# A change to a kernel

A Trainium2 kernel in Tile. Each change is traced through the code before it is run; then its result is given, and at the end why.

## The inputs

From the reference program:

~~~python
kernel_name = 'mk_gnn_resnorm_d4_gnn_r32_69cb88'
~~~

The reference program's inputs, by name, type and shape:

~~~text
x: float32 [3125, 128]
src: int32 [103125]
dst: int32 [103125]
edge_weight: float32 [103125]
L0_gnn_weight: float32 [128, 128]
L0_gnn_b: float32 [128]
L1_gnn_W: float32 [128, 128]
L1_gnn_att_src: float32 [4, 32]
L1_gnn_att_dst: float32 [4, 32]
L1_gnn_gat_bias: float32 [128]
L1_gnn_skip_W: float32 [128, 128]
L1_gnn_skip_b: float32 [128]
L1_gnn_ln_g: float32 [128]
L1_gnn_ln_b: float32 [128]
L2_gnn_Wq: float32 [128, 128]
L2_gnn_Wk: float32 [128, 128]
L2_gnn_Wv: float32 [128, 128]
L2_gnn_Wo: float32 [128, 128]
L3_gnn_w1_l: float32 [128, 256]
L3_gnn_w1_r: float32 [128, 256]
L3_gnn_b1: float32 [256]
L3_gnn_w2_l: float32 [256, 128]
L3_gnn_w2_r: float32 [256, 128]
L3_gnn_b2: float32 [128]
~~~

## The kernel

This version passes the check below. Parts that the changes do not touch are left out, as marked.

~~~python
from contextlib import ExitStack
import concourse.bass as bass
from concourse import mybir
from concourse.masks import make_identity
from concourse._compat import with_exitstack
F32 = mybir.dt.float32
BF16 = mybir.dt.bfloat16
F16 = mybir.dt.float16
F32R = mybir.dt.float32r
I32 = mybir.dt.int32
AF = mybir.ActivationFunctionType
OP = mybir.AluOpType
AX = mybir.AxisListType
PSUM = bass.MemoryType.PSUM
P = 128
N = 3125
NB = 25
NP = NB * P
NF = N // P
NR = N - NF * P
E = 103125
# ... lines 22 to 28 left out
H, C = 4, 32
# ... lines 30 to 34 left out
):
    nc = tc.nc
    cst = ctx.enter_context(tc.tile_pool(name="cst", bufs=1))
# ... lines 38 to 41 left out
    ident = cst.tile([P, P], F32, name="ident")
# ... lines 43 to 55 left out
    def after_all(d, those):
        for e in those:
            info = mybir.DependencyInfo(mybir.DependencyClass.Sync, mybir.DependencyReason.DATA)
            tc.add_manual_dep(d.ins, e.ins.name, info, reason="additions to the table")
    with ExitStack() as st:
        ep = st.enter_context(tc.tile_pool(name="ep", bufs=1))
# ... lines 62 to 70 left out
        rest = E - full
# ... lines 72 to 102 left out
        g_row = row("g_row", l1_g, P)
        b_row = row("b_row", l1_b, P)
# ... lines 105 to 159 left out
    def copy(o, i):
        evac[0] ^= 1
        if evac[0]:
            nc.scalar.copy(o, i)
        else:
            nc.vector.tensor_copy(o, i)
    def transposed(ps, o, i):
        for b0, n in GB:
# ... lines 168 to 172 left out
        for b0, n in GB:
# ... lines 174 to 181 left out
        for b0, n in GB:
# ... lines 183 to 191 left out
    def layer_norm(o, i):
        with tc.tile_pool(name="ln", bufs=1) as lp:
            bs = lp.tile([P, NB, 6], F32, name="bs")
            mv = lp.tile([P, NB, 2], F32, name="mv")
# ... lines 196 to 199 left out
            sd = lp.tile([P, NB], F32, name="sd")
# ... lines 201 to 205 left out
    with ExitStack() as st:
        fp = st.enter_context(tc.tile_pool(name="fp0", bufs=1))
        cp = st.enter_context(tc.tile_pool(name="cp0", bufs=2))
        ps = st.enter_context(tc.tile_pool(name="ps0", bufs=1, space=PSUM))
        ap = st.enter_context(tc.tile_pool(name="ap0", bufs=1, space=PSUM))
        xT = fp.tile([P, NP], F32, name="xT")
# ... lines 212 to 228 left out
    with ExitStack() as st:
        lp = st.enter_context(tc.tile_pool(name="lp1", bufs=1))
        asr = lp.tile([P, H, NP], F32, name="asr")
        adc = lp.tile([P, NB, H], F32, name="adc")
        with tc.tile_pool(name="fp1", bufs=1) as fp, tc.tile_pool(name="ps1", bufs=4, space=PSUM) as ps:
            xT = fp.tile([P, NP], F32, name="xT")
# ... lines 235 to 250 left out
        cp = st.enter_context(tc.tile_pool(name="cp1", bufs=2))
        sp = st.enter_context(tc.tile_pool(name="sp1", bufs=3))
        ps = st.enter_context(tc.tile_pool(name="ps1b", bufs=4, space=PSUM))
# ... lines 254 to 320 left out
    with ExitStack() as st:
        lp = st.enter_context(tc.tile_pool(name="lp2", bufs=1))
        qT = lp.tile([P, NP], F32, name="qT")
        kT = lp.tile([P, NP], F32, name="kT")
        with tc.tile_pool(name="fp2", bufs=1) as fp, tc.tile_pool(name="ps2", bufs=4, space=PSUM) as ps:
            xT = fp.tile([P, NP], F32, name="xT")
# ... lines 327 to 332 left out
        cp = st.enter_context(tc.tile_pool(name="cp2", bufs=2))
        sp = st.enter_context(tc.tile_pool(name="sp2", bufs=3))
        ps = st.enter_context(tc.tile_pool(name="ps2b", bufs=3, space=PSUM))
        ss = st.enter_context(tc.tile_pool(name="ss2", bufs=3, space=PSUM))
        ap = st.enter_context(tc.tile_pool(name="ap2", bufs=2, space=PSUM))
        for i in range(NB):
# ... lines 339 to 357 left out
            nc.vector.reciprocal(z, z)
            acc = ap.tile([P, 512], F32, name="acc")
            ct = cp.tile([P, NB, P], F32, name="ct")
            for b0, n in GB:
                tr = ps.tile([P, 512], F32, name="tr")
                for k in range(n):
                    nc.tensor.transpose(tr[:, k * P : (k + 1) * P], cc[:, (b0 + k) * P : (b0 + k + 1) * P], ident)
                copy(ct[:, b0 : b0 + n, :].rearrange("p b d -> p (b d)"), tr[:, : n * P])
            nc.sync.dma_start(ctd[:, :, i * P : (i + 1) * P].rearrange("b p d -> p b d"), ct)
            for b0, n in GB:
                tr = ps.tile([P, 512], F32, name="tr")
                for k in range(n):
                    nc.tensor.transpose(tr[:, k * P : (k + 1) * P], t[:, (b0 + k) * P : (b0 + k + 1) * P], ident)
                eT = sp.tile([P, 512], F32, name="eT")
# ... lines 372 to 378 left out
    with ExitStack() as st:
        fp = st.enter_context(tc.tile_pool(name="fp3", bufs=1))
        cp = st.enter_context(tc.tile_pool(name="cp3", bufs=3))
        ps = st.enter_context(tc.tile_pool(name="ps3", bufs=1, space=PSUM))
        ap = st.enter_context(tc.tile_pool(name="ap3", bufs=1, space=PSUM))
        rdeg = fp.tile([P, NB], F32, name="rdeg")
        nc.vector.tensor_scalar(rdeg, deg, 1.0, None, OP.max)
        nc.vector.reciprocal(rdeg, rdeg)
        rdr = fp.tile([P, NP], F32, name="rdr")
        for b0, n in GB:
            t = ps.tile([P, 512], F32, name="tr")
            for k in range(n):
                nc.tensor.transpose(t[:, k * P : (k + 1) * P], rdeg[:, b0 + k : b0 + k + 1].to_broadcast([P, P]), ident)
            copy(rdr[:, b0 * P : (b0 + n) * P], t[:, : n * P])
        def mean(o, i):
            acc = ap.tile([P, len(CH), 512], F32, name="acc")
            for b in range(NB):
                ct = cp.tile([P, NP], F32, name="ct")
                nc.sync.dma_start(ct, ctd[b])
                for k, (c, n) in enumerate(CH):
                    nc.tensor.matmul(acc[:, k, :n], i[:, b, :], ct[:, c : c + n], start=(b == 0), stop=(b == NB - 1))
            for k, (c, n) in enumerate(CH):
                nc.vector.tensor_tensor(o[:, c : c + n], acc[:, k, :n], rdr[:, c : c + n], OP.mult)
        xT = fp.tile([P, NP], F32, name="xT")
        transposed(ps, xT, x)
        aT = fp.tile([P, NP], F32, name="aT")
        mean(aT, x)
        uT = fp.tile([P, 2, NP], F32, name="uT")
        for f in range(2):
            for c, n in CH:
                t = ps.tile([P, 512], F32, name="tr")
                nc.tensor.matmul(t[:, :n], w1l[:, f * P : (f + 1) * P], aT[:, c : c + n], start=True, stop=False)
                nc.tensor.matmul(t[:, :n], w1r[:, f * P : (f + 1) * P], xT[:, c : c + n], start=False, stop=True)
                nc.scalar.activation(uT[:, f, c : c + n], t[:, :n], AF.Relu, bias=b1[:, f : f + 1])
        for b0, n in GB:
# ... lines 414 to 421 left out
        vT = fp.tile([P, NP], F32, name="vT")
# ... lines 423 to 434 left out
ER = 816
# ... lines 436 to 453 left out
QG = [(0, 12), (12, 13)]
GN = 13
LN = N - (NB - 1) * P
GT = [(0, 4), (4, 4), (8, 4), (12, 4), (16, 4), (20, 2), (22, 2), (24, 1)]
NE = N + 1
CN = [(c, min(512, NE - c)) for c in range(0, NE, 512)]
# ... lines 460 to 465 left out
):
    nc = tc.nc
    cst = ctx.enter_context(tc.tile_pool(name="f_cst", bufs=1))
# ... lines 469 to 472 left out
    ident = cst.tile([P, P], F32, name="f_ident")
    make_identity(nc, ident)
    ident_b = cst.tile([P, P], BF16, name="ident_b")
    nc.vector.tensor_copy(ident_b, ident)
    ones = cst.tile([P, P], F32, name="ones")
    nc.vector.memset(ones, 1.0)
# ... lines 479 to 484 left out
    def copy(o, i):
        rr[0] ^= 1
        if rr[0]:
            nc.scalar.copy(o, i)
        else:
            nc.vector.tensor_copy(o, i)
    def load(name, ap, shape):
        t = cst.tile(shape, F32, name=name)
        with tc.issue_after(x_load.ins):
# ... lines 494 to 499 left out
    def split3(pool, o, i, shape, name, room=None):
        nc.scalar.copy(o(0), i)
        t = pool.tile(room or shape, F32, name=name + "1")[:, 0 : shape[1]]
        nc.vector.tensor_tensor(t, i, o(0), OP.subtract)
        nc.scalar.copy(o(1), t)
        nc.vector.tensor_tensor(t, t, o(1), OP.subtract)
# ... lines 506 to 508 left out
    zero = ctx.enter_context(ExitStack())
    zps = zero.enter_context(tc.tile_pool(name="f_zps", bufs=1, space=PSUM))
    front = ctx.enter_context(ExitStack())
    kp = front.enter_context(tc.tile_pool(name="kp", bufs=2))
    op_ = front.enter_context(tc.tile_pool(name="f_oh", bufs=2))
    of_ = front.enter_context(tc.tile_pool(name="f_of", bufs=4))
    ep = front.enter_context(tc.tile_pool(name="f_ep", bufs=1))
    three = ctx.enter_context(ExitStack())
# ... lines 517 to 521 left out
    with ExitStack() as st:
# ... lines 523 to 527 left out
        rest = E - full * ER
        for t, v, pad, eng in ((dst_i, dst, 8000, nc.sync), (src_i, src, 0, nc.scalar), (w_f, ew, 0, nc.sync)):
# ... lines 530 to 533 left out
            eng.dma_start(t[full : full + 1, 0:rest], v[full * ER : E].rearrange("(p k) -> p k", p=1))
# ... lines 535 to 548 left out
        nc.vector.tensor_copy(diff[:, 0:1], ident[:, 0:1])
        nc.vector.tensor_tensor(diff[:, 1:], ident[:, 1:], ident[:, 0 : P - 1], OP.subtract)
# ... lines 551 to 577 left out
        nc.vector.tensor_tensor(less, wr[:, :, 0:RR], thr[:, :, None].to_broadcast([P, NG, RR]), OP.is_lt)
        cnt = ea.tile([P, NG], F32, name="cnt")
        nc.vector.tensor_reduce(cnt, less, AX.X, OP.add)
        nc.vector.tensor_tensor(cnt, cnt, wr[:, :, RR], OP.add)
        nc.vector.tensor_scalar(cnt, cnt, 1.0, 0.0, OP.subtract, OP.max)
# ... lines 583 to 585 left out
    for g in range(NG):
# ... lines 587 to 591 left out
        egs.append(eg)
    nc.gpsimd.memset(x[:, NF, :], 0.0)
    with tc.issue_after(td_store.ins):
        x_load = nc.sync.dma_start(x[:, 0:NF, :], x_in[0 : NF * P, :].rearrange("(b p) d -> p b d", p=P))
    nc.sync.dma_start(x[0:NR, NF, :], x_in[NF * P : N, :])
    def columns_of(g):
        eg = egs[g]
        kic = ep.tile([P, EW], F32, name="kic")
        nc.vector.tensor_scalar(
            kic.rearrange("p (a k) -> p a k", k=16), eg[:, :, 0, :], thr[:, g : g + 1], None, OP.subtract
# ... lines 602 to 608 left out
    def keys_of(kid, kic, wei):
# ... lines 610 to 615 left out
        for h in range(2):
            nc.tensor.transpose(t[:, h, :], kid[:, h * P : (h + 1) * P], ident)
            nc.tensor.transpose(t[:, 2 + h, :], kic[:, h * P : (h + 1) * P], ident)
        nc.scalar.copy(k_, t)
        t = cps.tile([P, 4, P], F32, name="t", tag="cw")
        for h in range(2):
            nc.tensor.transpose(t[:, h, :], wei[:, h * P : (h + 1) * P], ident)
        nc.scalar.activation(w_, t[:, 0:2, :], AF.Copy, scale=WS)
        def each(i, h):
            return i[:, h, :].rearrange("p (b w) -> p b w", w=BW)
        def pairs(i, h):
            return each(i, h)[:, :, :, None].to_broadcast([P, P // BW, BW, 2])
# ... lines 628 to 632 left out
        for h in range(2):
            nc.vector.tensor_tensor(each(wt, h), each(w_, h), w2[0][:, :, h, :, 0], OP.subtract)
# ... lines 635 to 637 left out
    def in_two(w_):
# ... lines 639 to 641 left out
        nc.gpsimd.tensor_scalar(u, u, WS, None, OP.subtract)
        nc.gpsimd.tensor_tensor(u, u, w_, OP.subtract)
# ... lines 644 to 657 left out
    g_row = row("f_g_row", l1_g, P)
    b_row = row("f_b_row", l1_b, P)
    att = cst.tile([P, 2 * H], F32, name="f_att")
    nc.gpsimd.memset(att, 0.0)
    for s, a in enumerate((l1_as, l1_ad)):
        for h in range(H):
            with tc.issue_after(x_load.ins):
# ... lines 665 to 680 left out
    for i in range(NL * WN, NP, 10):
        with tc.issue_after(x_load.ins):
            nc.sync.dma_start(wd[i : i + 10, :].rearrange("i k -> (i k)").rearrange("(p k) -> p k", p=P), none)
    def products_of_weights():
        nc.gpsimd.tensor_tensor(both, gb_row, sb_row, OP.add)
        tw = {}
        for name, w in (("l1", l1_wt), ("q", wqt), ("k", wkt), ("v", wvt)):
            t = zps.tile([P, P], F32, name="trw", tag="acc3")
            nc.tensor.transpose(t, w, ident)
# ... lines 690 to 700 left out
    def xw_of(b0, n):
        t = zps.tile([P, 512], F32, name="trx", tag="acc0")
        for k in range(n):
            nc.tensor.transpose(t[:, k * P : (k + 1) * P], x[:, b0 + k, :], ident)
        xT = ep.tile([P, 512], F32, name="f_xTb")
        nc.scalar.copy(xT[:, : n * P], t[:, : n * P])
        t = zps.tile([P, 512], F32, name="trx", tag="acc2")
        for k in range(n):
            nc.tensor.matmul(t[:, k * P : (k + 1) * P], xT[:, k * P : (k + 1) * P], l0_wt, start=True, stop=True)
# ... lines 710 to 712 left out
    def layer_norm(lp, o, i, blocks, scalar=False):
        b0, n = blocks
        bs = lp.tile([P, n, 6], F32, name="bs")
        mv = lp.tile([P, n, 2], F32, name="mv")
        for b in range(n):
            nc.vector.bn_stats(bs[:, b, :], i[:, b0 + b, :])
        for b in range(n):
            nc.vector.bn_aggr(mv[:, b, :], bs[:, b, :])
        sd = lp.tile([P, n], F32, name="sd")
        nc.vector.tensor_scalar(sd, mv[:, :, 1], EPS, None, OP.add)
        nc.scalar.activation(sd, sd, AF.Sqrt)
        nc.vector.reciprocal(sd, sd)
        if scalar:
            ms = lp.tile([P, n], F32, name="ms")
            nc.vector.scalar_tensor_tensor(ms, mv[:, :, 0], -1.0, sd, OP.mult, OP.mult)
            for b in range(n):
                nc.scalar.activation(
                    o[:, b0 + b, :], i[:, b0 + b, :], AF.Identity, bias=ms[:, b : b + 1], scale=sd[:, b : b + 1]
                )
            return
        for b in range(n):
            nc.vector.tensor_scalar(o[:, b0 + b, :], i[:, b0 + b, :], mv[:, b, 0:1], sd[:, b : b + 1], OP.subtract, OP.mult)
    def bias0(acc, n):
        for j in range(n):
            nc.tensor.matmul(acc[:, j, :], ones, l0_br, start=(j == 0), stop=False, skip_group_check=True)
    def adds0(pool, i, accs, blocks):
        b0, n = blocks
        steps = []
        for h in range(0, n, 10):
# ... lines 742 to 746 left out
            for j in range(h, h + m):
                steps.append(lambda j=j, a=cw[:, j - h, :]: nc.tensor.matmul(
# ... lines 749 to 751 left out
        return steps
# ... lines 753 to 762 left out
    sp = front.enter_context(tc.tile_pool(name="f_stg", bufs=2))
    SB = 2
    wv_ = wd.rearrange("(w i) (c d) -> w (i c) d", i=WN, d=P)
    def make(b):
# ... lines 767 to 773 left out
        def twos(k):
            k = k[:, b % 8, :, :, :].rearrange("p q w t -> p (q w) t")
            return k[:, :, None, :].to_broadcast([P, 2 * BW, P // 2, 2])
# ... lines 777 to 782 left out
        for o, k in ((ohd, kd2), (ohc, kc2)):
            for ww in some(0):
                nc.vector.tensor_tensor(
                    packed(o, ww), twos(k)[:, ww],
                    ramp.rearrange("p (a t) -> p a t", t=2)[:, None, :, :].to_broadcast(
# ... lines 788 to 792 left out
        for s in range(2):
# ... lines 794 to 796 left out
            wod.append(f)
# ... lines 798 to 810 left out
    with tc.issue_after(tip[0].ins), tc.issue_after(tip["keys"].ins):
# ... lines 812 to 814 left out
    for b in range(NBT):
# ... lines 816 to 818 left out
        if b % SB == 0:
            cs = sp.tile([P, NB, SB * BW * WN], BF16, name="cs")
            if b + SB == NBT:
                nc.gpsimd.memset(cs[:, :, ((SB - 1) * BW + LW) * WN :], 0.0)
        ws = sp.tile([P, BW, P], F32, name="ws")
        for k in range(0, nw, 4):
# ... lines 825 to 833 left out
            for j in range(4):
                for q in range(2):
                    w = q * BW + k + j
                    for s in range(2):
                        made = nc.tensor.matmul(
# ... lines 839 to 857 left out
        if b == NBT - 1:
            for i in range(0, ZA, 2):
                two = of_.tile([P, 2 * 8, P], F32, name="wod")
                for j in range(2):
                    nc.sync.dma_start(
                        two[:, j * 8 : j * 8 + NB - Z0, :].rearrange("p c d -> p (c d)"),
                        wd[(i + j) * P : (i + j + 1) * P, Z0 * P : NB * P],
                    )
                    extra.append((i + j, two[:, j * 8 : j * 8 + NB - Z0, :]))
# ... lines 867 to 874 left out
        if b == 2:
            with tc.issue_after(made.ins):
# ... lines 877 to 880 left out
            order = ExitStack()
# ... lines 882 to 890 left out
    for a, (b0, n) in zip(acc1, left):
# ... lines 892 to 900 left out
    i0 = (NBT - SB) * BW * WN
# ... lines 902 to 906 left out
    def turned(ps, xT, b0, n, tag="tr"):
        t = ps.tile([P, 512], F32, name="tr", tag=tag)
        for k in range(n):
            nc.tensor.transpose(t[:, k * P : (k + 1) * P], x[:, b0 + k, :], ident)
        copy(xT[:, b0 * P : (b0 + n) * P], t[:, : n * P])
    lp = ctx.enter_context(tc.tile_pool(name="f_p12", bufs=1))
    xT = lp.tile([P, NP], F32, name="f_xT")
    self_ = lp.tile([P, NB, H, C + 1], F32, name="self_")
    vo = self_.rearrange("p b h c -> p b (h c)")
    nq = lp.tile([P, NB], F32, name="nq")
# ... lines 917 to 922 stand in the diff
        due.append((now[0] + k, f))
    def step():
        todo = [f for k, f in due if k <= now[0]]
        due[:] = [(k, f) for k, f in due if k > now[0]]
        for f in todo:
            f()
        now[0] += 1
    def bank():
        return spare[-1]()
    def highest(sp, v, n):
        t = bank()
        nc.tensor.transpose(t[0:n, 0:P], v, ident)
        m = sp.tile([P, 1], F32, name="m_all")
        nc.vector.memset(m, 0.0)
        nc.vector.tensor_reduce(m[0:n, :], t[0:n, 0:P], AX.X, OP.max)
        d = sp.tile([P, 2 * H], F32, name="d_all")[:, 0:n]
        nc.vector.tensor_scalar(d, ident[:, 0:n], m[:, 0:1], None, OP.mult)
        return d
    def spread(d, n, o):
# ... lines 942 to 948 stand in the diff
            nc.vector.bn_stats(bs[:, b, :], i[:, i0 + b, :])
        for b in range(n):
# ... lines 951 to 961 stand in the diff
            nc.scalar.activation(
                o[:, i0 + b, :], i[:, i0 + b, :], AF.Identity, bias=ms[:, b : b + 1], scale=sd[:, b : b + 1]
            )
    def turn4(junk, b0, n):
        def one():
# ... lines 967 to 973 stand in the diff
            for k in range(m):
                b = b0 + k0 + k
                nc.tensor.matmul(t[:, 2 * k * P : 2 * (k + 1) * P], xT[:, b * P : (b + 1) * P], wyv, start=True, stop=True)
            def out_():
                for k in range(m):
                    b = b0 + k0 + k
                    nc.scalar.activation(
                        junk.tile([P, P], BF16, name="junk2"), t[:, 2 * k * P : (2 * k + 1) * P], AF.Square,
                        accum_out=nq[:, b : b + 1],
                    )
                nc.vector.tensor_copy(
# ... lines 985 to 1035 stand in the diff
        sa = l1.tile([P, NB, 2 * H], F32, name="sa")
        nas = l1.tile([P, NB, H], F32, name="nas")
        bas = l1.tile([P, NB, H], F32, name="bas")
        fa = l1.tile([P, 2, NB, H], F32, name="fa")
        fb = l1.tile([P, 2, NB, H], F32, name="fb")
        own1 = l1.tile([P, NB, H], F32, name="own1")
        km = l1.tile([P, H], F32, name="km")
        add_ = dram.tile([H, NP], F32, name="add_")
        nc.gpsimd.memset(vp[:, :, :, 0, V1 - 1 : V1], 1.0)
# ... lines 1045 to 1048 left out
        fp = st.enter_context(tc.tile_pool(name="f_fp1", bufs=2))
        cp = st.enter_context(tc.tile_pool(name="f_cp1", bufs=6))
        mp = st.enter_context(tc.tile_pool(name="f_mp1", bufs=6))
        dp = st.enter_context(tc.tile_pool(name="f_dp1", bufs=2))
        tail = ExitStack()
# ... lines 1054 to 1056 left out
        def scores1(g):
            b0, n = GB[g]
            tag = f"acc{min(g, 2) if b0 < Z0 else 1}"
            turned(zps, xT, b0, n, tag)
            t, a = (t8, b0) if b0 < Z0 else (zps.tile([P, 512], F32, name="tr_s", tag="acc0"), 0)
            for k in range(n):
                nc.tensor.matmul(
                    t[:, (a + k) * 2 * H : (a + k + 1) * 2 * H], xT[:, (b0 + k) * P : (b0 + k + 1) * P], watt,
# ... lines 1065 to 1069 left out
            nc.tensor.matmul(t[0:H, : n * P], watt[:, H:], xT[:, b0 * P : (b0 + n) * P], start=True, stop=True)
            ad = fp.tile([H, 512], F32, name="ad", bufs=1)
# ... lines 1072 to 1078 left out
        def factors(b0, n):
            b = slice(b0, b0 + n)
            kb = km[:, None, :].to_broadcast([P, n, H])
            ta = fp.tile([P, NB, H], F32, name="ta", bufs=1)[:, 0:n]
            nc.vector.tensor_tensor(ta, sa[:, b, 0:H], kb, OP.subtract)
            u = fp.tile([P, NB, H], F32, name="u", bufs=1)[:, 0:n]
            nc.vector.tensor_tensor(u, sa[:, b, H:], kb, OP.add)
            e = fp.tile([P, 2, NB, H], F32, name="e", bufs=1)[:, :, 0:n]
# ... lines 1087 to 1096 left out
        def values(b):
            n = min(2, NB - b)
            t = zps.tile([P, 2, P], F32, name="trw2", tag=f"acc{b // 2 % 2}")
            for k in range(n):
                nc.tensor.matmul(t[:, k, :], xT[:, (b + k) * P : (b + k + 1) * P], l1_wt, start=True, stop=True)
            h_ = t[:, 0:n].rearrange("p b (h c) -> p b h c", c=C)
            v = fp.tile([P, 2, H, 2 * F1], F32, name="v")[:, 0:n]
            for s in range(2):
                nc.vector.tensor_tensor(
                    v[:, :, :, s * F1 : s * F1 + C], h_, fa[:, s, b : b + n, :, None].to_broadcast([P, n, H, C]), OP.mult
                )
                nc.gpsimd.tensor_copy(v[:, :, :, s * F1 + C], fa[:, s, b : b + n])
            nc.gpsimd.tensor_tensor(
                self_[:, b : b + n, :, 0:C], v[:, :, :, 0:C], own1[:, b : b + n, :, None].to_broadcast([P, n, H, C]),
                OP.mult,
            )
            split3(fp, lambda s: vp[:, b : b + n, :, s, 0 : 2 * F1], v, [P, n, H, 2 * F1], "vs", [P, 2, H, 2 * F1])
            for k in range(n):
                nc.vector.tensor_scalar(
                    vp[:, b + k, :, :, 2 * F1 : 3 * F1], vp[:, b + k, :, :, F1 : 2 * F1], -1.0, None, OP.mult
                )
# ... lines 1118 to 1123 stand in the diff
                adr = dp.tile([P, GN * P], F32, name="adr")
                nc.sync.dma_start(
                    adr[:, : n * P],
                    bass.AP(tensor=add_.tensor, offset=add_.offset + h * NP + i0 * P, ap=[[0, P], [1, n * P]]),
                )
                adrs[g, h] = adr
            ct = cp.tile([P, GN * P], BF16, name="ct1")
# ... lines 1131 to 1144 stand in the diff
        keep = {}
        def top():
            heads(t8, 0, Z0)
            ex = fp.tile([P, H], F32, name="ex", bufs=1)
            nc.vector.tensor_reduce(ex, sa[:, 0:Z0, 0:H].rearrange("p b h -> p h b"), AX.X, OP.max)
            keep["d"] = highest(fp, ex, H)
        marks[7] = top
        marks[9] = lambda: (spread(keep["d"], H, km), factors(0, Z0))
        ready = 0
        for i in range(NB):
# ... lines 1155 to 1158 left out
            if i in (19, 21, 23):
                masks(*items[(i - 19) // 2])
            if i >= 13 and i % 2:
                values(ready)
                ready += 2
        tail.close()
        sp = st.enter_context(tc.tile_pool(name="f_sp1", bufs=2))
        later(3, lambda: scores1(Z0 // 4))
        later(5, lambda: scores1(Z0 // 4 + 1))
        later(7, lambda: factors(Z0, NB - Z0))
        for g, (b0, n) in enumerate(left):
            end0(acc1[g], b0, n)
        def in_range():
# ... lines 1172 to 1188 stand in the diff
                return acc[k // 2][:, k % 2 * HW : (k % 2 + 1) * HW].rearrange("p (s c) -> p s c", s=3)[:, :, a:z]
            nc.tensor.matmul(
# ... lines 1191 to 1197 stand in the diff
        def skips(b, last):
            n = min(4, last - b)
            t = bank()
            for k in range(n):
# ... lines 1202 to 1213 stand in the diff
            pool = lp if last else sp
            nz = pool.tile([P, GN, PW], F32, name="nz")[:, 0:n]
            for k in range(0, n, 2):
                m = min(2, n - k)
                nc.vector.tensor_reduce(
                    nz[:, k : k + m], acc[k // 2][:, 0 : m * HW].rearrange("p (b s c) -> p b c s", s=3, c=PW), AX.X, OP.add
                )
            hi = nz[:, :, 0:F1]
            lo = nz[:, :, F1 : 2 * F1]
            fbb = [fb[:, s, i0 : i0 + n, h, None].to_broadcast([P, n, F1]) for s in range(2)]
# ... lines 1224 to 1226 left out
            nc.gpsimd.tensor_tensor(hi, hi, self_[:, i0 : i0 + n, h, :], OP.add)
            if h == 0:
                nc.gpsimd.tensor_copy(deg[:, i0 : i0 + n], nz[:, :, 2 * F1])
            def quotients():
                rz = pool.tile([P, GN], F32, name="rz")[:, 0:n]
                nc.vector.tensor_scalar(rz, hi[:, :, C], 1e-38, None, OP.max)
                nc.vector.reciprocal(rz, rz)
                nc.gpsimd.tensor_tensor(
                    hi[:, :, 0:C], hi[:, :, 0:C], rz[:, :, None].to_broadcast([P, n, C]), OP.mult
# ... lines 1236 to 1252 stand in the diff
            if (g, h, c) == (1, 0, 0):
                zero.close()
                ap = st.enter_context(tc.tile_pool(name="f_ap1", bufs=1, space=PSUM))
                spare.append(lambda: ap.tile([P, 512], F32, name="few"))
            if c == 0:
                if g == 0:
                    acc = [zps.tile([P, 512], F32, name="acc1", tag=f"acc{k}") for k in (3, 4, 2)]
# ... lines 1260 to 1290 stand in the diff
    cb3 = ctx.enter_context(tc.tile_pool(name="f_cb3", bufs=4))
    ips = {}
    def in_parts(g, i):
        n = GB[g][1]
        o = p3.tile([P, n, 2, P], F32R, name=f"ip{g}")
        nc.scalar.copy(o[:, :, 0, :], i)
        nc.vector.tensor_tensor(o[:, :, 1, :], i, o[:, :, 0, :], OP.subtract)
        return o
    turns3 = [0]
    early = {}
    def loaded(i):
        t = cb3.tile([P, CW], BF16, name="ct3", bufs=5)
        w = 1
        for d in i.shape[1:]:
            w *= d
        o = t[:, 0:w]
        if len(i.shape) == 3:
            o = o.rearrange("p (b n) -> p b n", b=i.shape[1])
        nc.sync.dma_start(o, i)
        return t, w
    def widened(t, w, on_v=2):
        o = cb3.tile([P, CW], F32R, name="cr3")
        turns3[0] += 1
        if turns3[0] % on_v == 0:
# ... lines 1315 to 1321 left out
    with ExitStack() as st:
        l2 = st.enter_context(tc.tile_pool(name="f_lp2", bufs=1))
        yT = l2.tile([P, NP], F32, name="yT")
        cp = st.enter_context(tc.tile_pool(name="f_cp2", bufs=3))
        ss = st.enter_context(tc.tile_pool(name="f_ss2", bufs=3, space=PSUM))
        ap = st.enter_context(tc.tile_pool(name="f_ap2", bufs=1, space=PSUM))
        spare.append(lambda: ss.tile([P, 512], F32, name="s"))
        ends.append(l2)
        def turned_y(a, n):
            t = bank()
            nc.tensor.matmul(t[:, :n], wyv[:, 0:P], xT[:, a : a + n], start=True, stop=True)
            copy(yT[:, a : a + n], t[:, :n])
        def degrees():
            nc.vector.tensor_scalar(rdeg, deg, 1.0, None, OP.max)
            nc.vector.reciprocal(rdeg, rdeg)
            rd_ = dram.tile([NB, P], F32, name="rd_")
            t = bank()
            nc.tensor.transpose(t[0:NB, 0:P], rdeg, ident)
# ... lines 1340 to 1343 left out
        items = [(q, c) for q in range(len(QG)) for c in range(NB)]
        es = {}
        split = QG[1][0] * P
        def scores(q, c):
            i0, n = QG[q]
            w = min(n * P, N - i0 * P)
            ct = cp.tile([P, 13 * P], BF16, name="ct2")
            nc.sync.dma_start(ct[:, :w], ctd[c, :, i0 * P : i0 * P + w])
# ... lines 1352 to 1354 left out
            for a, m in SN[q]:
                s = ss.tile([P, 512], F32, name="s")
                nc.tensor.matmul(
                    s[:, :m], xT[:, c * P : (c + 1) * P], yT[:, i0 * P + a : i0 * P + a + m], start=True, stop=True
                )
                nc.scalar.activation(e[:, a : a + m], s[:, :m], AF.Exp, bias=nm[:, q : q + 1], scale=scale)
                nc.vector.tensor_tensor(e[:, a : a + m], e[:, a : a + m], ct[:, a : a + m], OP.mult)
            es[q, c] = e
        def products2(acc, q, c, k):
            nc.tensor.matmul(
                acc[k // 3][:, (k % 3) * (P + 1) : (k % 3 + 1) * (P + 1)], es[q, c][:, k * P : (k + 1) * P],
                vo[:, c, 0 : P + 1], start=(c == 0 and k % 3 == 0),
                stop=(c == NB - 1 and (k % 3 == 2 or k == QG[q][1] - 1)), skip_group_check=True,
            )
        def finish2(q):
            i0, n = QG[q]
            halves = [(i0, n // 2), (i0 + n // 2, n - n // 2)]
            keep = {}
            def one(h):
                keep[h] = norm1(ends[-1], r, *halves[h])
                later(1, lambda: two(h))
            def two(h):
                norm2(keep[h], x, r, *halves[h])
                if h == 0:
                    later(1, lambda: one(1))
                elif q == 0:
                    for g in range(3):
                        later(1 + g, lambda g=g: ips.update({g: in_parts(g, x[:, 4 * g : 4 * g + 4, :])}))
            if q == 0:
                later(1, lambda: one(0))
# ... lines 1385 to 1388 left out
        scores(*items[0])
        acc = None
        for x_, (q, c) in enumerate(items):
# ... lines 1392 to 1394 left out
            step()
# ... lines 1396 to 1407 left out
            if x_ + 1 < len(items):
                scores(*items[x_ + 1])
# ... lines 1410 to 1412 left out
            elif c == NB - 1:
# ... lines 1414 to 1418 left out
                for k0 in range(0, n, 3):
# ... lines 1420 to 1423 left out
                    nc.vector.reciprocal(z[:, 0:m], z[:, 0:m])
# ... lines 1425 to 1432 left out
    HB = 3
    HC = 3
    with ExitStack() as st:
        fp = st.enter_context(tc.tile_pool(name="f_fp3", bufs=1))
        lp = st.enter_context(tc.tile_pool(name="f_lp3", bufs=2))
        ps = st.enter_context(tc.tile_pool(name="f_ps3", bufs=1, space=PSUM))
        ap = st.enter_context(tc.tile_pool(name="f_ap3", bufs=1, space=PSUM))
        aT = fp.tile([P, NP], F32, name="f_aT")
        uT = fp.tile([P, 2, NP], F32, name="f_uT")
# ... lines 1442 to 1446 left out
        def add1(ct, b, k):
            for s in range(2):
                done = nc.tensor.matmul(
                    acc[k][:, : CN[k][1]], ips[b // 4][:, b % 4, s, :], ct, start=(b == 0 and s == 0),
# ... lines 1451 to 1453 left out
        for b in range(NB - HB):
            for h in range(2):
                ct = early[b, h] if b < 2 else widened(*loaded(half3(b, h)))
                for k in ((0, 1, 2), (3, 4, 5, 6))[h]:
                    a = CN[k][0] - h * CN[3][0]
                    done = add1(ct[:, a : a + CN[k][1]], b, k)
            if 3 <= b < 17 and b % 2:
                with tc.issue_after(done.ins):
                    turned(ps, xT, *GB[(b - 3) // 2])
            if b == 18:
                sd = fp.tile([P, 2], F32, name="f_sumdeg")
                nc.vector.tensor_reduce(sd[:, 0:1], deg, AX.X, OP.add)
                nc.vector.tensor_reduce(sd[:, 1:2], whole.rearrange("p h k -> p (h k)"), AX.X, OP.add)
                t = ps.tile([P, 512], F32, name="tr")
                nc.tensor.matmul(t[:, 0:2], ones, sd, start=True, stop=True)
# ... lines 1469 to 1475 left out
        def hidden(k):
            c, n = CN[k]
            for f in range(2):
                t = ap.tile([P, 512], F32, name=f"acc3_{k}") if f == 0 else ps.tile([P, 512], F32, name="tr")
                nc.tensor.matmul(t[:, :n], w1l[:, f * P : (f + 1) * P], aT[:, c : c + n], start=True, stop=False)
                nc.tensor.matmul(t[:, :n], w1r[:, f * P : (f + 1) * P], xT[:, c : c + n], start=False, stop=True)
# ... lines 1482 to 1500 left out
        for k in range(K + 3):
            if k < K:
                c, n = CN[k]
                ct = widened(*loaded(ctd[NB - HB : NB, :, c : c + n].rearrange("b p n -> p b n")))
                for b in range(HB):
                    add1(ct[:, b * n : (b + 1) * n], NB - HB + b, k)
# ... lines 1507 to 1513 left out
        mv = fp.tile([P, NB, 2], F32, name="mv3")
        sg = {}
        by = {}
        def add2(acc, ct, b):
            for p in range(2):
                nc.tensor.matmul(
                    acc, ups[b // 4][:, b % 4, p, :], ct, start=(b == 0 and p == 0), stop=(b == NB - 1 and p == 1)
# ... lines 1521 to 1527 left out
        def turned_back(c, n):
# ... lines 1529 to 1531 left out
            for j in range(m):
                w = min(P, n - j * P)
                nc.tensor.transpose(t[0:w, j, :], sg[c][:, j * P : j * P + w], ident)
# ... lines 1535 to 1539 left out
        def moments(b, n):
# ... lines 1541 to 1543 left out
            ] + [lambda j=j: nc.vector.bn_aggr(mv[:, b + j, :], bs[:, j, :]) for j in range(n)]
        def some(name, n, d=F32):
            return lp.tile([P, 13], d, name=name)[:, 0:n]
        def root(b0, n, again):
            va = some("var3", n)
            sd = some("sd3", n)
            nc.vector.tensor_scalar(va, mv[:, b0 : b0 + n, 1], EPS, None, OP.add)
            nc.scalar.activation(sd, va, AF.Sqrt)
            if again:
                nc.scalar.activation(some("back3", 1), deg[:, 0:1], AF.Sigmoid)
            return b0, n, sd
        def factors3(b0, n, sd):
            ms = some("ms3", n)
            nc.vector.reciprocal(sd, sd)
            nc.vector.scalar_tensor_tensor(ms, mv[:, b0 : b0 + n, 0], -1.0, sd, OP.mult, OP.mult)
            for j in range(n):
                by[b0 + j] = sd[:, j : j + 1], ms[:, j : j + 1]
        def scaled(b0, n, on_v=False):
            for b in range(b0, b0 + n):
                sd, ms = by[b]
                if on_v:
                    nc.vector.tensor_scalar(x[:, b, :], r[:, b, :], sd, ms, OP.mult, OP.add)
                else:
                    nc.scalar.activation(x[:, b, :], r[:, b, :], AF.Identity, bias=ms, scale=sd)
# ... lines 1568 to 1597 left out
        after = iter(())
        first = [(bank3(k - 1, CN[k][1]), *CN[k]) for k in (1, 2, 3)]
        for b in range(NB):
            ct = widened(*loaded(ctd[b, :, CN[1][0] : CN[4][0]]))
            for acc, c, n in first:
                a = c - CN[1][0]
                add2(acc, ct[:, a : a + n], b)
        after = finish3(first)
        then = [(bank3(k - 1, CN[k][1]), *CN[k]) for k in (4, 5, 6)]
        for b in range(NB):
            ct = widened(*loaded(ctd[b, :, CN[4][0] : NE]), 3)
            for acc, c, n in then:
                a = c - CN[4][0]
                add2(acc, ct[:, a : a + n], b)
# ... lines 1612 to 1614 left out
        after = finish3(then)
        halves = [(bank3(6, 256), 0, 256), (bank3(0, 256), 256, 256)]
        held = []
        for b0 in (0, 3, 6, 9, 12, 13, 16, 19, 22):
            m = 1 if b0 == NB - HD - 1 else TW
            ct = widened(*loaded(ctd[b0 : b0 + m, :, 0:512].rearrange("b p n -> p b n")))
            if b0 >= NB - HD:
                held += [(b0 + j, ct[:, j * 512 : (j + 1) * 512]) for j in range(m)]
                continue
            for j in range(m):
                for acc, c, n in halves:
                    add2(acc, ct[:, j * 512 + c : j * 512 + c + n], b0 + j)
# ... lines 1627 to 1630 left out
        with tc.manual_schedule(engines={mybir.EngineType.DVE, mybir.EngineType.Activation}):
            one, two = halves
            for b, ct in held:
                add2(one[0], ct[:, 0:256], b)
            sigmoid(*one, nc.vector)
            for b, ct in held[: TW * 3]:
                add2(two[0], ct[:, 256:512], b)
            turned_back(0, 256)
            for b, ct in held[TW * 3 :]:
                add2(two[0], ct[:, 256:512], b)
            sigmoid(*two, nc.vector)
# ... lines 1642 to 1644 left out
            nc.scalar.activation(some("root3", 1), deg[:, 0:1], AF.Sqrt)
# ... lines 1646 to 1666 left out
def kernel(**inputs):
# ... lines 1668 to 1673 left out
    for name in _INS:
        a = _np.ascontiguousarray(inputs[name])
        arrays[f"in_{name}_dram"] = a
        args.append(nc.dram_tensor(f"in_{name}_dram", a.shape, mybir.dt.from_np(a.dtype), kind="ExternalInput").ap())
    for i, (shape, dtype) in enumerate(_OUTS):
        dt = mybir.dt.from_np(_np.dtype(dtype))
        args.append(nc.dram_tensor(f"out_{i}_dram", shape, dt, kind="ExternalOutput").ap())
# ... lines 1681 to 1684 left out
~~~

## The check

Each version is built for the chip and then run in the instruction-level simulator with its race detector on. The run must end, and the outputs must be finite and agree with the reference within bounds. A version can fail by a data race, a semaphore race, a deadlock, NaN or inf, wrong values, a read of memory that it has not written, or a refusal by the build. The simulator fills memory that was never written with NaN and refuses most reads of bytes that still belong to an earlier tile. Tile gives a tile its slot at its first write; tiles of one tag take their slots in the order in which the code first writes them, while other ready work may be reordered; a deadlock over slots is found when the kernel is built.

## Change 1, to the kernel above

~~~diff
--- before.py
+++ after.py
@@ -917,6 +917,7 @@
     nm = lp.tile([P, len(QG)], F32, name="f_nm")
     due = []
     now = [0]
+    lag = [1]
     spare = []
     ends = []
     def later(k, f):
@@ -942,7 +943,22 @@
         t = bank()
         nc.tensor.matmul(t[:, 0:n], ones, d, start=True, stop=True)
         nc.vector.tensor_copy(o, t[:, 0:n])
-    def norm1(sp, i, i0, n):
+    def most(sp, v, n, then):
+        t = bank()
+        nc.tensor.transpose(t[0:n, 0:P], v, ident)
+        def seen():
+            m = sp.tile([P, 1], F32, name="m_all")
+            nc.vector.memset(m, 0.0)
+            nc.vector.tensor_reduce(m[0:n, :], t[0:n, 0:P], AX.X, OP.max)
+            d = sp.tile([P, 2 * H], F32, name="d_all")[:, 0:n]
+            nc.vector.tensor_scalar(d, ident[:, 0:n], m[:, 0:1], None, OP.mult)
+            later(1, lambda: widely(d))
+        def widely(d):
+            t = bank()
+            nc.tensor.matmul(t[:, 0:n], ones, d, start=True, stop=True)
+            later(lag[0], lambda: then(t[:, 0:n]))
+        later(lag[0], seen)
+    def moments1(sp, i, i0, n):
         bs = sp.tile([P, 13, 6], F32, name="bs1")[:, 0:n]
         mv = sp.tile([P, 13, 2], F32, name="mv1")[:, 0:n]
         for b in range(n):
@@ -951,11 +967,20 @@
             nc.vector.bn_aggr(mv[:, b, :], bs[:, b, :])
         sd = sp.tile([P, 13], F32, name="sd1")[:, 0:n]
         nc.vector.tensor_scalar(sd, mv[:, :, 1], EPS, None, OP.add)
+        return mv, sd
+    def norm1(sp, i, i0, n):
+        mv, sd = moments1(sp, i, i0, n)
         nc.scalar.activation(sd, sd, AF.Sqrt)
         return sp, mv, sd
-    def norm2(state, o, i, i0, n):
+    def norm2(state, o, i, i0, n, on_v=False):
         sp, mv, sd = state
         nc.vector.reciprocal(sd, sd)
+        if on_v:
+            for b in range(n):
+                nc.vector.tensor_scalar(
+                    o[:, i0 + b, :], i[:, i0 + b, :], mv[:, b, 0:1], sd[:, b : b + 1], OP.subtract, OP.mult
+                )
+            return
         ms = sp.tile([P, 13], F32, name="ms1")[:, 0:n]
         nc.vector.scalar_tensor_tensor(ms, mv[:, :, 0], -1.0, sd, OP.mult, OP.mult)
         for b in range(n):
@@ -967,7 +992,7 @@
             t = bank()
             for k in range(n):
                 nc.tensor.transpose(t[:, k * P : (k + 1) * P], x[:, b0 + k, :], ident)
-            later(1, lambda: copy(xT[:, b0 * P : (b0 + n) * P], t[:, 0 : n * P]))
+            later(lag[0], lambda: copy(xT[:, b0 * P : (b0 + n) * P], t[:, 0 : n * P]))
         def two(k0):
             m = min(2, n - k0)
             t = bank()
@@ -985,51 +1010,70 @@
                     vo[:, b0 + k0 : b0 + k0 + m, 0:P],
                     t[:, 0 : 2 * m * P].rearrange("p (b t d) -> p b t d", t=2, d=P)[:, :, 1, :],
                 )
-            later(1, out_)
+            later(lag[0], out_)
         return one, two
     def bound2(sp, q):
         i0, n = QG[q]
         mq = sp.tile([P, 1], F32, name="mq")
         nc.vector.tensor_reduce(mq, nq[:, i0 : i0 + n], AX.X, OP.max)
-        d = highest(sp, mq, 1)
-        def rest():
+        def rest(t):
             mm = sp.tile([P, 1], F32, name="mm")
-            spread(d, 1, mm)
-            nc.scalar.activation(mm, mm, AF.Sqrt)
+            nc.scalar.activation(mm, t, AF.Sqrt)
             nc.vector.tensor_scalar(nm[:, q : q + 1], mm, -1.0001, None, OP.mult)
-        later(1, rest)
-    def finish1(sp, i0, n, gap, turns_at, bounds):
-        rs = r[:, i0 : i0 + n, :]
-        xs = x[:, i0 : i0 + n, :]
+        later(1, lambda: most(sp, mq, 1, rest))
+    def finish1(sp, i0, n, gap, on_v):
         keep = {}
         def first_norm():
-            keep["a"] = norm1(sp, r, i0, n)
-            later(gap[0], first_scale)
+            keep["a"] = moments1(sp, r, i0, n)
+            later(gap, first_root)
+        def first_root():
+            nc.scalar.activation(keep["a"][1], keep["a"][1], AF.Sqrt)
+            later(gap, first_scale)
         def first_scale():
-            norm2(keep["a"], r, r, i0, n)
-            nc.gpsimd.tensor_tensor(rs, rs, g_row[:, None, :].to_broadcast([P, n, P]), OP.mult)
-            nc.gpsimd.tensor_tensor(rs, rs, b_row[:, None, :].to_broadcast([P, n, P]), OP.add)
-            nc.gpsimd.tensor_tensor(rs, rs, xs, OP.add)
-            later(gap[1], second_norm)
+            mv, sd = keep["a"]
+            nc.vector.reciprocal(sd, sd)
+            for b in range(n):
+                i = r[:, i0 + b, :]
+                nc.vector.scalar_tensor_tensor(i, i, mv[:, b, 0:1], g_row, OP.subtract, OP.mult)
+                nc.vector.scalar_tensor_tensor(i, i, sd[:, b : b + 1], x[:, i0 + b, :], OP.mult, OP.add)
+            later(1, second_norm)
         def second_norm():
-            keep["b"] = norm1(sp, r, i0, n)
-            later(gap[0], second_scale)
-        def second_scale():
-            norm2(keep["b"], x, r, i0, n)
-            nc.gpsimd.memset(vo[:, i0 : i0 + n, P : P + 1], 1.0)
-            k = gap[2]
-            for b in range(0, n, 4):
-                m = min(4, n - b)
-                one, two = turn4(sp, i0 + b, m)
+            keep["b"] = moments1(sp, r, i0, n)
+            later(gap, second_root)
+        def second_root():
+            sd = keep["b"][1]
+            nc.scalar.activation(sd, sd, AF.Sqrt)
+            later(gap, lambda: norm2((sp, *keep["b"]), x, r, i0, n, on_v))
+        first_norm()
+    def turns1(sp, i0, n, each):
+        steps = []
+        for b in range(0, n, 4):
+            m = min(4, n - b)
+            one, two = turn4(sp, i0 + b, m)
+            steps.append(one)
+            steps.append(lambda two=two: two(0))
+            if m > 2:
+                steps.append(lambda two=two: two(2))
+        steps[0]()
+        for k, f in enumerate(steps[1:]):
+            later((k + 1) * each, f)
+    def turns2(sp, i0, n):
+        for b in range(0, n, 4):
+            m = min(4, n - b)
+            one, two = turn4(sp, i0 + b, m)
+            k = b // 4 * 3
+            if k:
                 later(k, one)
-                later(k + turns_at[0], lambda two=two: two(0))
-                if m > 2:
-                    later(k + turns_at[1], lambda two=two: two(2))
-                k += turns_at[2]
-            later(k, lambda: nc.gpsimd.tensor_tensor(xs, xs, xs, OP.add))
-            for q in bounds:
-                later(k + 1, lambda q=q: bound2(sp, q))
-        first_norm()
+            else:
+                one()
+            for a in range(0, m, 2):
+                later(k + 2, lambda two=two, a=a: two(a))
+    def doubled(i0, n):
+        nc.gpsimd.memset(vo[:, i0 : i0 + n, P : P + 1], 1.0)
+        for k in range(0, n, 3):
+            m = min(3, n - k)
+            xs = x[:, i0 + k : i0 + k + m, :]
+            later(k // 3, lambda xs=xs: nc.gpsimd.tensor_tensor(xs, xs, xs, OP.add))
     with ExitStack() as st:
         l1 = st.enter_context(tc.tile_pool(name="f_lp1", bufs=1))
         vp = l1.tile([P, NB, H, 3, V1], BF16, name="vp")
@@ -1118,6 +1162,7 @@
         items = [(g, h, c) for g in range(len(IG)) for h in range(H) for c in range(NB)]
         adrs = {}
         ready_ = {}
+        pins = {}
         def masks(g, h, c):
             i0, n = IG[g]
             if c == 0:
@@ -1131,14 +1176,14 @@
             nc.sync.dma_start(ct[:, : n * P], ctd[c, :, i0 * P : (i0 + n) * P])
             m = mp.tile([P, GN * P], BF16, name="cm")
             if c % 5 == 2:
-                nc.vector.scalar_tensor_tensor(
+                pins["v"] = nc.vector.scalar_tensor_tensor(
                     m[:, : n * P], adrs[g, h][:, : n * P], nas[:, c, h : h + 1], ct[:, : n * P], OP.is_gt, OP.mult
                 )
             else:
-                nc.scalar.activation(
+                pins["a"] = nc.scalar.activation(
                     m[:, : n * P], adrs[g, h][:, : n * P], AF.Relu, bias=bas[:, c, h : h + 1], scale=UP
                 )
-                nc.vector.tensor_tensor(m[:, : n * P], m[:, : n * P], ct[:, : n * P], OP.min)
+                pins["v"] = nc.vector.tensor_tensor(m[:, : n * P], m[:, : n * P], ct[:, : n * P], OP.min)
             ready_[g, h, c] = (ct, m)
         spare.append(lambda: zps.tile([P, 512], F32, name="few", tag="acc1"))
         marks = {3: lambda: scores1(0), 4: lambda: (scores1(1), scores1(2)), 5: lambda: scores1(3), 6: lambda: scores1(4)}
@@ -1172,17 +1217,16 @@
             ex = fp.tile([P, 2 * H], F32, name="ex2", bufs=1)
             nc.vector.tensor_reduce(ex[:, 0:H], sa[:, :, 0:H].rearrange("p b h -> p h b"), AX.X, OP.max)
             nc.vector.tensor_reduce(ex[:, H:], nas.rearrange("p b h -> p h b"), AX.X, OP.max)
-            d = highest(fp, ex, 2 * H)
-            def rest():
+            def rest(t):
                 ka = fp.tile([P, 2 * H], F32, name="ka", bufs=1)
-                spread(d, 2 * H, ka)
+                nc.vector.tensor_copy(ka, t)
                 nc.vector.tensor_tensor(ka[:, 0:H], ka[:, 0:H], km, OP.subtract)
                 nc.vector.tensor_scalar(ka[:, 0:H], ka[:, 0:H], 2.0, None, OP.mult)
                 nc.vector.tensor_tensor(ka[:, H:], ka[:, H:], km, OP.add)
                 sm = fp.tile([P, 1], F32, name="sm", bufs=1)
                 nc.vector.tensor_reduce(sm, ka, AX.X, OP.max)
                 nc.vector.tensor_scalar(good[:, 0:1], sm, GA, None, OP.is_le)
-            later(1, rest)
+            later(1, lambda: most(fp, ex, 2 * H, rest))
         def products(acc, g, h, c, k):
             ct, m = ready_[g, h, c]
             def out_(a, z):
@@ -1191,7 +1235,7 @@
                 out_(F1, PW), ct[:, k * P : (k + 1) * P], vp[:, c, h, :, 2 * F1 : V1],
                 start=(c == 0 and k % 2 == 0), stop=False, skip_group_check=True,
             )
-            nc.tensor.matmul(
+            pins["p"] = nc.tensor.matmul(
                 out_(0, 2 * F1), m[:, k * P : (k + 1) * P], vp[:, c, h, :, 0 : 2 * F1],
                 start=False, stop=(c == NB - 1 and (k % 2 == 1 or k == IG[g][1] - 1)), skip_group_check=True,
             )
@@ -1202,12 +1246,12 @@
                 nc.tensor.matmul(
                     t[:, k * P : (k + 1) * P], xT[:, (b + k) * P : (b + k + 1) * P], l1_swt, start=True, stop=True
                 )
-            later(1, lambda: nc.vector.tensor_tensor(
+            later(lag[0], lambda: nc.vector.tensor_tensor(
                 r[:, b : b + n, :], t[:, 0 : n * P].rearrange("p (b d) -> p b d", d=P),
                 both[:, None, :].to_broadcast([P, n, P]), OP.add,
             ))
             if b + n < last:
-                later(3, lambda: skips(b + n, last))
+                later(lag[0] + 1, lambda: skips(b + n, last))
         def sums(acc, g, h):
             i0, n = IG[g]
             last = (g, h) == (len(IG) - 1, H - 1)
@@ -1236,17 +1280,22 @@
                 )
                 rh = r[:, i0 : i0 + n, h * C : (h + 1) * C]
                 nc.gpsimd.tensor_tensor(rh, rh, hi[:, :, 0:C], OP.add)
-                if h < H - 1:
-                    return
                 if last:
-                    later(1, lambda: finish1(ends[-1], i0, n, (1, 3, 1), (2, 3, 3), (1,)))
-                    return
-                for b in range(0, n, 4):
-                    later(6 + 4 * b, lambda b=b: finish1(
-                        ends[-1], i0 + b, min(4, n - b), (2, 6, 3), (2, 4, 6), (0,) if b + 4 >= n else ()
-                    ))
-            later(1 if last else 6 if g or h else 16, quotients)
+                    later(1, lambda: finish1(ends[-1], i0, n, 1, True))
+                    later(8, lambda: turns2(ends[-1], i0, n))
+                    later(9, lambda: doubled(i0, n))
+                    later(20, lambda: bound2(ends[-1], 1))
+            def finished():
+                for k, b in enumerate(range(0, n, 4)):
+                    later(15 * k, lambda b=b: finish1(sp, i0 + b, min(4, n - b), 2, False))
+                    later(15 * k + 12, lambda b=b: turns1(sp, i0 + b, min(4, n - b), 5))
+                later(58, lambda: doubled(i0, n))
+                later(57, lambda: bound2(sp, 0))
+            later(1 if last else 9 if g or h else 18, quotients)
+            if (g, h) == (0, H - 1):
+                later(20, finished)
         ends.append(sp)
+        made = 3
         acc = None
         for x_, (g, h, c) in enumerate(items):
             i0, n = IG[g]
@@ -1260,31 +1309,44 @@
                     acc += [zpp.tile([P, 512], F32, name="acc1", tag=k) for k in ("tr_sa", "left0", "left1")]
                 else:
                     acc = [ap.tile([P, 512], F32, name=f"acc1_{k}") for k in range((n + 1) // 2)]
-            if (g, h, c) in ((0, 1, 2), (1, 0, 8)):
+            if (g, h, c) == (0, 1, 0):
+                lag[0] = 4
+            if (g, h, c) in ((0, 1, 0), (1, 0, 1)):
                 later(0, lambda: skips(i0, i0 + n))
             if (g, h, c) == (0, 2, 12):
                 later(0, in_range)
-            step()
+            if x_ % 5 == 4 and 2 <= x_ // 10 <= 9:
+                b = (x_ - 24) // 5 * 2
+                if b < NB:
+                    xs = x[:, b : min(b + 2, NB), :]
+                    nc.gpsimd.tensor_tensor(xs, xs, b_row[:, None, :].to_broadcast([P, xs.shape[1], P]), OP.add)
+            with ExitStack() as behind:
+                if x_ >= NB:
+                    for i in pins.values():
+                        behind.enter_context(tc.issue_after(i.ins))
+                step()
             if g == 0 and h == 0 and ready < NB and ready <= c + 4:
                 values(ready)
                 ready += 2
-            for y_ in range(max(3, x_ + 2), min(x_ + 3, len(items))):
-                masks(*items[y_])
+            while made < min(x_ + (3 if x_ < 20 else 4), len(items)):
+                masks(*items[made])
+                made += 1
             if x_ < 2:
                 for k in range(8):
                     products(acc, g, h, c, k)
                 for k in range(8, n):
                     for c_ in range(2 * c):
                         products(acc, g, h, c_, k)
-            elif c < NB - 2:
+            elif c < NB - 3:
                 for k in range(n):
                     products(acc, g, h, c, k)
             elif c == NB - 1:
                 for k in range(0, n, 2):
-                    for c_ in (NB - 2, NB - 1):
+                    for c_ in range(NB - 3, NB):
                         for k_ in range(k, min(k + 2, n)):
                             products(acc, g, h, c_, k_)
                 sums(acc, g, h)
+        lag[0] = 1
     p3 = ctx.enter_context(tc.tile_pool(name="f_p3", bufs=1))
     rdeg = p3.tile([P, NB], F32, name="f_rdeg")
     rdr = p3.tile([P, NP], F32, name="f_rdr")
~~~

### Trace

**Step 1. The hunks in order.**
- 917: `lag = [1]`, a mutable delay.
- 942: `most`/`widely` replace `highest`+`spread` for bounds. They use a `bank()` PSUM tile twice, plus `m_all` and `d_all`, and are chained by `later`. `norm1` is split into `moments1` and a root.
- 951: `norm2` gains `on_v`.
- 967, 985: the copies of `turn4` wait `lag[0]`.
- 985 on: `bound2` goes through `most`. `finish1` is rewritten in five stages. `turns1`, `turns2` and `doubled` are new. They touch `r`, `x`, `xT`, `vo`, `nq`, `nm`.
- 1118, 1131, 1191: `pins` records the last mask and product instructions.
- 1172: `in_range` uses `most`.
- 1202: `skips` uses `lag`.
- 1236: new delays for `quotients`, `finished`, and the last group.
- 1260: `lag` becomes 4, `b_row` is added to `x` early, `issue_after` surrounds `step()`, masks are made three ahead, and products are held for three `c`. Then `lag[0] = 1`.

**Step 2. What `later` means.** `due.append((now[0] + k, f))`. `step` runs entries with `k <= now[0]` in list order, then increments. A call made inside a step at time X with k=0 therefore runs at X+1, and with k=1 also at X+1. Entries keep insertion order inside one step. Count `now` so that item x_ of the 200 items steps at time x_. After its step, `sums` sees x_+1.

**Step 3. Mask slots.** `cp` and `mp` have 6 buffers. At x_=20 `made` goes from 22 to 24. At x_=24 masks 25, 26 and 27 exist, while 22, 23 and 24 await products: six tiles. Tile 27 takes the slot of 21, whose products were written at x_=21 (`elif c < NB - 3` admits c up to 21). The held set `range(NB - 3, NB)` is 22, 23, 24. No c is skipped or doubled, and the count fits exactly.

**Step 4. Do the pins make a cycle?** `pins` holds instructions already traced, so every edge points backward in the program. Group 0 values are `"v"`, `"a"` and `"p"`, all set by x_=25 (masks 0 to 27, products). No forward edge is added.

**Step 5. The single `few` bank with lag 4.** `skips` at 25 writes, evacuates at 29, then runs at 30 (34) and 35 (39). `quotients` of (0,0) is at 25+18=43, after `r` is written. `in_range` at 62: `most` 63, `seen` 67, `widely` 68, `then` 72. Group 1 `skips` run at 101, 106, 111, 116, with the last evacuation at 120. The bank never overlaps here.

**Step 6. Group 0 finish.** `sums` at x_=99 gives `quotients` at 109 and `finished` at 120. The first `finish1` runs at 121: root 123, scale 125, moments 126, root 128, `norm2` 130. `turns1` is at 132, 147 and 162. Its last `two(2)` is at 172, out at 176. `bound2` at 177 reads `nq` columns 0 to 11, all written. Its chain ends at 187. `doubled` at 178 follows the last transpose of `x` at 162. This group is in order.

**Step 7. `b_row` moved.** At x_=24, 29, ..., 84, `b` is 0, 2, ..., 24. The last `xs` has one block. `first_scale` then forms ((r-mean)*g)*sd + (x+b), equal to the former sum. `x` blocks were transposed for layer 1 by time 5. The operands of `scalar_tensor_tensor` are two SBUF tensors starting at partition 0 and a [P,1] scalar. The quadrants are equal, so the hang described in the Trainium skill, "VectorE: DVE Perf Modes", does not arise.

**Step 8. Last group, timing.** `sums` at x_=199 gives `quotients` at T=201, in the layer 2 loop. `finish1` T+1, root T+2, scale T+3, moments T+4, root T+5, `norm2` T+6. `turns2` T+8, `doubled` T+9, `bound2` T+20. `lag` is 1. With i0=12 and n=13, `turns2` gives:
- b=0: `one` T+8, copy T+9, `two` T+10, out T+11.
- b=4: k=3, `one` T+11, `two` T+13.
- b=8: k=6, `one` T+14, `two` T+16.
- b=12: k=9, `one` T+17, `two` T+19, `out_` T+20.

The writes for c=12 land at 212, where x_=12 of layer 2 first needs `vo`, provided the unseen lines add no steps.

**Step 9. Does doubling come after the transposes?** `doubled` at T+9 issues `later(k // 3, ...)`: blocks 12-14 at T+10, 15-17 at T+10, 18-20 at T+11, 21-23 at T+12, 24 at T+13. `one` for blocks 16-19 runs `nc.tensor.transpose(... x[:, b0 + k, :] ...)` at T+11, after 16 and 17 were doubled. Blocks 20-23 (T+14) and 24 (T+17) are all doubled. `xT` thus holds 2x for 16, 17 and 20-24. The old code queued the doubling after every `turn4`. This is a wrong-value fault on every schedule, since dependencies follow program order.

**Step 10. Is `nq` complete when `bound2` reads it?** At T+20 both `bound2` and the `out_` of block 24 are due. `bound2` was appended at T, `out_` at T+19, so `nc.vector.tensor_reduce(mq, nq[:, i0 : i0 + n], ...)` comes first. It covers column 24. The only printed writer of that column is `accum_out=nq[:, b : b + 1]` in that later `out_`. The read is of a column of `nq` not yet written. Formerly `out_` of block 24 was at T+6+10+2+1=T+19 and `bound2` at T+20, so the order was right.

**Step 11. And `nm`?** `bound2` T+20, `most` T+21, `seen` T+22, `widely` T+23, `rest` T+24=225, which is x_=25. `scores(*items[25])` is issued at x_=24 and reads `bias=nm[:, q : q + 1]` with q=1, also unwritten by then. The old chain wrote it at T+21. Lines 1385 to 1407 are partly unseen, so this one is weaker, but step 10 does not depend on them: both entries share one time.

**Step 12. Weighing.** The slots, pins, bank use and group 0 hold. Three faults sit in the last group. The doubled `xT` only shows as wrong values when outputs are compared. The reduce over `nq[:, 12:25]` takes an unwritten column on every schedule, and is met during the run, before any comparison. If those bytes pass, `nm` could be wrong. The forecast is a read of unwritten memory first, with NaN or wrong values as the alternatives.

Verdict before the run: it reads memory that it has not written, or goes out of bounds (chance of passing: 4 in 100).

### Result

The version read memory that it had not written, or went out of bounds.

~~~text
RuntimeError: Attempt to read data for sbuf tensor nq_6451 (id: 403) accessed memory that's potentially conflicting with
  - ohd_5844 (line 772, id: 373)
~~~

## Trying a fix

Step 10 found this fault. The message names `nq_6451` as read and `ohd_5844` as the earlier holder of those bytes; the reduce in `bound2` precedes the last `out_`. Steps 9 and 11 give the same slip for doubling and for `nm`, so a repair must order all three.

~~~diff
--- before.py
+++ after.py
@@ -1021,5 +1021,5 @@
             nc.scalar.activation(mm, t, AF.Sqrt)
             nc.vector.tensor_scalar(nm[:, q : q + 1], mm, -1.0001, None, OP.mult)
-        later(1, lambda: most(sp, mq, 1, rest))
+        most(sp, mq, 1, rest)
     def finish1(sp, i0, n, gap, on_v):
         keep = {}
@@ -1069,10 +1069,10 @@
             for a in range(0, m, 2):
                 later(k + 2, lambda two=two, a=a: two(a))
-    def doubled(i0, n):
+    def doubled(i0, n, wait=0):
         nc.gpsimd.memset(vo[:, i0 : i0 + n, P : P + 1], 1.0)
         for k in range(0, n, 3):
             m = min(3, n - k)
             xs = x[:, i0 + k : i0 + k + m, :]
-            later(k // 3, lambda xs=xs: nc.gpsimd.tensor_tensor(xs, xs, xs, OP.add))
+            later(wait + k // 3, lambda xs=xs: nc.gpsimd.tensor_tensor(xs, xs, xs, OP.add))
     with ExitStack() as st:
         l1 = st.enter_context(tc.tile_pool(name="f_lp1", bufs=1))
@@ -1283,6 +1283,6 @@
                 if last:
                     later(1, lambda: finish1(ends[-1], i0, n, 1, True))
-                    later(8, lambda: turns2(ends[-1], i0, n))
-                    later(9, lambda: doubled(i0, n))
+                    later(7, lambda: turns2(ends[-1], i0, n))
+                    later(9, lambda: doubled(i0, n, 5))
                     later(20, lambda: bound2(ends[-1], 1))
             def finished():
~~~

With T=201, `norm2` stays at T+6, transposes run at T+7, 10, 13 and 16, and the last `out_` at T+19 precedes `bound2` at T+20. The direct `most` brings `rest` to T+23=224, just before `scores(*items[25])`. Doubling runs from T+14 to T+18, block 24 last, while the ones column stays at T+9. The `nm` deadline has no spare step, and unseen lines could hide another reader; the risk looks modest. Chance of passing: 84 in 100.

The patched version passed the check.

The run confirms the patched order as a whole, though not on a chip. It cures the fault: with `turns2` moved to T+7, the last `out_`, at T+19, now precedes `bound2`. The doubling wait and the direct `most` were not tested alone. No stage is given up, but group 0's `most` also moves, from 178 to 177. Another place to mend is the call: `bound2` at T+21 would also clear `nq`, but make `nm` later still. `nm` is in time in the passing run.

## Why change 1 failed

The rule is the code's: entries due together run in the order appended, and a reader traced ahead of its producer gets no dependency on it. Before the change one counter `k` placed every `two`, then the doubling at `k` and the bound at `k + 1`, so the bound followed the last `out_`. The fixed delays dropped that tie.

On a chip (not run) the reduce would take stale `ohd` bytes in place of block 24's norm, so `nm` could be wrong. How far outputs would move is not settled, but the doubled `x` corrupts `xT` there in any case.

The trace in hindsight. The forecast before the change's run was right. Step 10 decided it and holds. The absolute times in steps 5 to 8 and 11 assume that `now` equals the item index and that left-out lines add no steps; the tie in step 10 needs neither.

The failing run settles which fault is met first; it does not test steps 9 and 11. The patched version has neither of their orders: blocks are doubled from T+14, each after its own `one`, and block 24 at T+18 after the last `one` at T+16. Calling `most` directly while `lag[0]` is 1 puts `rest` at T+23, the step that precedes `scores` of item 25 on the same assumption.

To carry over. When a change replaces chained delays with fixed ones in a deferred-call queue, compute the due step of the last producer and of its reader, and of the last reader and of whatever then overwrites those bytes, and where two of them tie compare the order in which they were appended.
